# A change to a kernel

A Trainium2 kernel in Tile for eight cores. Each change is traced through the code before it is run; then its result is given, and at the end why.

## The inputs

From the reference program:

~~~python
kernel_name = 'mk_conv_preact_d1_conv_nhwc64_5c4015'
_drawn_inputs = setup_float32
def setup_float32(seed: int = 0):
    np.random.seed(seed)
    _w = jnp.asarray
    def _rec_inputs():
        import jax
        import jax.numpy as jnp
        _gk = jax.random.key(0)
        x = -0.0004039 + 1 * jax.random.normal(jax.random.fold_in(_gk, 1), (1, 512, 384, 64), jnp.float32)
        return x
    x = _rec_inputs()
    def _L0_conv_setup():
        import jax, jax.numpy as jnp
        import numpy as np
        INF = 1000000000.0
        EPS = 1e-05
        def layer_norm(x, g, b):
            mu = jnp.mean(x, axis=-1, keepdims=True)
            var = jnp.mean(jnp.square(x - mu), axis=-1, keepdims=True)
            return (x - mu) * jax.lax.rsqrt(var + EPS) * g + b
        key = jax.random.key(0)
        ks = jax.random.split(key, 12)
        B, S, N = (1, 512, 384)
        c_in, c_hid, c_z, H = (64, 32, 128, 8)
        d = c_hid * H
        sc = lambda fan: 1.0 / np.sqrt(fan)
        return {'m': jax.random.normal(ks[0], (B, S, N, c_in), jnp.float32), 'z': jax.random.normal(ks[1], (B, N, N, c_z), jnp.float32), 'mask': jnp.ones((B, N, N), jnp.float32), 'gamma_m': jnp.ones((c_in,), jnp.float32), 'beta_m': jnp.zeros((c_in,), jnp.float32), 'gamma_z': jnp.ones((c_z,), jnp.float32), 'beta_z': jnp.zeros((c_z,), jnp.float32), 'w_z': jax.random.normal(ks[2], (c_z, H), jnp.float32) * sc(c_z), 'b_z': jnp.zeros((H,), jnp.float32), 'w_v': jax.random.normal(ks[3], (c_in, d), jnp.float32) * sc(c_in), 'b_v': jnp.zeros((d,), jnp.float32), 'w_g': jax.random.normal(ks[4], (c_in, d), jnp.float32) * sc(c_in), 'b_g': jnp.zeros((d,), jnp.float32), 'w_o': jax.random.normal(ks[5], (d, c_in), jnp.float32) * sc(d), 'b_o': jnp.zeros((c_in,), jnp.float32)}
    _L0_conv_all = _L0_conv_setup()
    _L0_conv_in = {k: v for k, v in _L0_conv_all.items() if k in ('z', 'mask', 'gamma_m', 'beta_m', 'gamma_z', 'beta_z', 'w_z', 'b_z', 'w_v', 'b_v', 'w_g', 'b_g', 'w_o', 'b_o', )}
    del _L0_conv_all
    return {
        "x": x,
        "L0_conv_z": _L0_conv_in["z"],
        "L0_conv_mask": _L0_conv_in["mask"],
        "L0_conv_gamma_m": _L0_conv_in["gamma_m"],
        "L0_conv_beta_m": _L0_conv_in["beta_m"],
        "L0_conv_gamma_z": _L0_conv_in["gamma_z"],
        "L0_conv_beta_z": _L0_conv_in["beta_z"],
        "L0_conv_w_z": _L0_conv_in["w_z"],
        "L0_conv_b_z": _L0_conv_in["b_z"],
        "L0_conv_w_v": _L0_conv_in["w_v"],
        "L0_conv_b_v": _L0_conv_in["b_v"],
        "L0_conv_w_g": _L0_conv_in["w_g"],
        "L0_conv_b_g": _L0_conv_in["b_g"],
        "L0_conv_w_o": _L0_conv_in["w_o"],
        "L0_conv_b_o": _L0_conv_in["b_o"],
    }
def setup_float32(seed=0):
    import zlib
    import numpy as np
    out = dict(_drawn_inputs(seed))
    spreads = {'L0_conv_gamma_m': (1.0, 0.6),
     'L0_conv_beta_m': (0.0, 0.1),
     'L0_conv_gamma_z': (1.0, 0.6),
     'L0_conv_beta_z': (0.0, 2.0),
     'L0_conv_b_z': (0.0, 2.0),
     'L0_conv_b_v': (0.0, 0.1),
     'L0_conv_b_g': (0.0, 2.0),
     'L0_conv_b_o': (0.0, 0.1)}
    factors = {}
    for name, (base, spread) in spreads.items():
        noise = np.random.default_rng([zlib.crc32(name.encode()), seed]).standard_normal(out[name].shape)
        drawn = base * np.exp(spread * noise) if base else spread * noise
        out[name] = jnp.asarray(drawn.astype(out[name].dtype))
    for name, factor in factors.items():
        out[name] = (out[name] * factor).astype(out[name].dtype)
    return out
def setup_inputs():
    return {k: jnp.asarray(v).astype(jnp.bfloat16) for k, v in setup_float32(0).items()}
~~~

## The kernel

This version passes the check below. Parts that the changes do not touch are left out, as marked.

~~~python
from contextlib import ExitStack
import ml_dtypes
import numpy as np
from concourse import mybir
from concourse.libnrt import ArmIdentity
from concourse.replica_groups import get_dma_mask_from_physical
BF = mybir.dt.bfloat16
F32 = mybir.dt.float32
I32 = mybir.dt.int32
ET = mybir.EngineType
AF = mybir.ActivationFunctionType
OP = mybir.AluOpType
AX = mybir.AxisListType
S = 64
N = 384
NQ = 48
H = 8
SBUF_CHUNKS = 1
CHUNKS = [4] * 10 + [2] * 10
ROWS = 2
VBUFS = 6
LOOKAHEAD = 1
RBS = {10: 2, 18: 3}
EARLY = 2
GRAM = (0, 3)
FILL = (2, 2, 1, 1, 1, 1, 1, 0)
ZFREE = 3
BNC = [u for u in range(8) if u not in GRAM]
NOSYNC = mybir.DependencyInfo(mybir.DependencyClass.NoSync, mybir.DependencyReason.DATA)
def input_shard_spec():
    c = ("core_a", "core_b", "hbm")
    return {
        "x": (None, c, None, None),
        "L0_conv_z": (None, c, None, None),
        "L0_conv_mask": (None, c, None),
    }
class Plan:
    LAT = 0.15
    def __init__(self, rings):
        self.ops, self.rings = [], {r: (n, []) for r, n in rings.items()}
    def op(self, prio, engs, fn, deps=(), takes=None, at=0.0):
        o = {"prio": prio, "engs": engs, "fn": fn, "deps": list(deps), "takes": takes, "users": [], "end": None, "at": at, "n": len(self.ops)}
        self.ops.append(o)
        return o
    def use(self, holder, *ops):
        holder["users"] += ops
    def run(self, tune=()):
        for n, p, e in tune:
            o = self.ops[n]
            o["prio"] = p
            if e:
                o["engs"] = {e: o["engs"][e]}
        free, todo, order = {}, list(self.ops), []
        while todo:
            cand = []
            for o in todo:
                if any(d["end"] is None for d in o["deps"]):
                    continue
                t = max([o["at"]] + [d["end"] + (0.0 if "PE" in o["engs"] and "PE" in d["engs"] else self.LAT) for d in o["deps"]])
                if o["takes"]:
                    n, held = self.rings[o["takes"]]
                    if len(held) >= n:
                        old = held[-n]
                        if any(u["end"] is None for u in old["users"]):
                            continue
                        t = max([t] + [u["end"] + self.LAT for u in old["users"]])
                e, d = min(o["engs"].items(), key=lambda ed: max(t, free.get(ed[0], 0.0)) + ed[1])
                cand.append((max(t, free.get(e, 0.0)), o, e, d))
            assert cand, "no operation can start"
            t0 = min(c[0] for c in cand)
            e0 = min((c for c in cand if c[0] <= t0 + 1e-9), key=lambda c: c[1]["prio"])[2]
            t, o, e, d = min((c for c in cand if c[2] == e0 and c[0] <= t0 + 0.1), key=lambda c: (c[1]["prio"], c[1]["n"]))
            o["end"] = free[e] = t + d
            if o["takes"]:
                self.rings[o["takes"]][1].append(o)
            todo.remove(o)
            order.append((t, len(order), o, e))
# ... lines 78 to 110 stand in the diff
def kernel(tc, ins, outs):
    nc = tc.nc
    out = outs[0]
    x = ins["x"]
    z = ins["L0_conv_z"]
    mask = ins["L0_conv_mask"]
    arms = _arm_of_logical()
    P64 = np.eye(64) - 1.0 / 64
    P128 = np.eye(128) - 1.0 / 128
    idx = np.arange(128)
    grp = ((idx[:, None] % 64) // 2 == (idx[None, :] % 64) // 2) / 32.0
    pbd = np.kron(np.eye(2), P64)
    pdup = np.concatenate([np.concatenate([P64, P64], 1)] * 2, 0)
    cf = np.concatenate([P128, grp, pbd, pdup], 1).astype(np.float32)
    hot = np.zeros((128, 2, 32))
    for par in range(2):
        for uh in range(2):
            hot[64 * uh:64 * uh + 64, par, 2 * par + uh] = 1.0 / 64
    onesz = np.zeros((128, 4, 32))
    for s_ in range(4):
        onesz[:, s_, 8 * s_:8 * s_ + 8] = 1.0 / 128
    spread = np.zeros((128, 2, 2, 128))
    for hf in range(2):
        for mi2 in range(2):
            for uh in range(2):
                for par in range(2):
                    spread[64 * hf + 32 * mi2 + 2 * par + uh, mi2, uh, 64 * par:64 * par + 64] = 1.0
    cb = np.concatenate([a.reshape(128, -1) for a in (hot, onesz, spread)], 1).astype(ml_dtypes.bfloat16)
    cf_t = nc.inline_tensor(cf, name="tab_f32")
    cb_t = nc.inline_tensor(cb, name="tab_bf16")
    with ExitStack() as st:
        cp = st.enter_context(tc.sbuf_pool(name="consts", bufs=1))
        big = st.enter_context(tc.sbuf_pool(name="big", bufs=1))
        vp = st.enter_context(tc.sbuf_pool(name="vp", bufs=VBUFS))
        lp = st.enter_context(tc.sbuf_pool(name="lp", bufs=2))
        gp = st.enter_context(tc.sbuf_pool(name="gp", bufs=2))
        psB = st.enter_context(tc.psum_pool(name="psB", bufs=2))
        ps0 = ExitStack()
        psC = ps0.enter_context(tc.psum_pool(name="psC", bufs=3))
        psM = ps0.enter_context(tc.psum_pool(name="psM", bufs=1))
        def bank(name, dt=F32, w=512):
            return psM.tile([128, w], dt, tag="m1", name=name)
        def accbank(name):
            return psC.tile([128, 512], F32, tag="acc", name=name)
        def bank2(name, dt=F32, w=512):
            return psB.tile([128, 2, w], dt, tag="b2", name=name)
        def vtile(name):
            return vp.tile([128, 3072], BF, tag="v", name=name)
        def col(name):
            return ins["L0_conv_" + name][:].rearrange("(p o) -> p o", o=1)
        nc.scalar.preload_act_table_set("natural_log_exp_and_others")
        identt = cp.tile([128, 128], BF, name="ident")
        nc.gpsimd.memset(identt[:], 0.0)
        nc.gpsimd.affine_select(out=identt[:], in_=identt[:], compare_op=OP.not_equal, fill=1.0, base=0,
                                pattern=[[-1, 128]], channel_multiplier=1)
        ident = identt[:]
        XC = 8
        xa = []
        for i in range(S // XC):
            t = big.tile([96, XC * 256], BF, tag=f"xa{i}", name="xa")
            nc.sync.dma_start(out=t[:].rearrange("p (s f) -> p s f", s=XC),
                              in_=x[0, i * XC:(i + 1) * XC].rearrange("s (p j) c -> p s (j c)", j=4))
            xa.append(t[:].rearrange("p (s j c) -> p s j c", s=XC, j=4))
        vecs = cp.tile([128, 9], BF, name="vecs")
        wz = cp.tile([128, 8], BF, name="wz")
        wvg = cp.tile([64, 512], BF, name="wvg")
        wo = cp.tile([128, 2, 64], BF, name="wo")
        bo = cp.tile([128, 64], BF, name="bo")
        mk = cp.tile([128, 3, N], BF, name="mk")
        cfs = cp.tile([128, 512], F32, name="cfs")
        cbs = cp.tile([128, cb.shape[1]], BF, name="cbs")
        nc.sync.dma_start(out=wz[:], in_=ins["L0_conv_w_z"][:, :])
        nc.sync.dma_start(out=cfs[:], in_=cf_t[:, :])
        nc.sync.dma_start(out=cbs[:], in_=cb_t[:, :])
        nc.sync.dma_start(out=wvg[:, 0:256], in_=ins["L0_conv_w_v"][:, :])
        nc.sync.dma_start(out=wvg[:, 256:512], in_=ins["L0_conv_w_g"][:, :])
        nc.gpsimd.dma_start(out=vecs[:, 2:3], in_=col("gamma_z"))
        nc.gpsimd.dma_start(out=vecs[0:64, 0:1], in_=col("gamma_m"))
        nc.gpsimd.dma_start(out=vecs[0:64, 1:2], in_=col("beta_m"))
        nc.gpsimd.dma_start(out=vecs[:, 3:4], in_=col("beta_z"))
# ... lines 191 to 205 left out
        lrows = [t[64 * t_:64 * t_ + 64] for t in lasts for t_ in range(2)]
        cc = st.enter_context(tc.collective(
            replica_groups=[list(range(8))],
            shared_outs=[stats_all[:]] + [w_all[:, g_] for g_ in range(3)] + [t[:] for t in stag] + lrows,
# ... lines 210 to 216 left out
        for g_ in range(3):
            for t_ in range(4):
                nc.sync.dma_start(out=mk[32 * t_:32 * t_ + 32, g_, :],
                                  in_=mask[0, 16 * g_:16 * g_ + 16, :].rearrange("(s t o) k -> t s o k", t=4, o=1)[t_].to_broadcast([4, 8, N]))
        st.enter_context(tc.manual_schedule(engines={ET.PE, ET.Activation, ET.DVE, ET.Pool, ET.SP}))
# ... lines 222 to 257 left out
        def setup_mask(g_):
            def f(e):
                nc.gpsimd.tensor_scalar(out=mt[:, g_, :], in0=mk[:, g_, :], scalar1=-1.0, scalar2=1e9, op0=OP.add, op1=OP.mult)
# ... lines 261 to 317 left out
        def gsum(u4):
            def f(e):
                if u4 == GRAM[0]:
                    tl["gsum"] = accbank("gsum")
                for t_ in range(4):
                    nc.tensor.matmul(tl["gsum"][32 * t_:32 * t_ + 32, 0:512], one32[:],
                                     xa[u4][:, 2 * t_:2 * t_ + 2, :, :].rearrange("p s j c -> p (s j c)"), start=(u4 == GRAM[0]), stop=(u4 == GRAM[-1]))
# ... lines 325 to 467 left out
        def v_evac(m, half, e="ACT"):
            dst = vq[m][:, :, half * 2:half * 2 + 2, :].rearrange("p b a d -> p b (a d)")
            pv = tl["pv", m, half]
            if e == "DVE":
# ... lines 472 to 490 left out
        def v_part(m, half):
            v_mm(m, half)
            v_evac(m, half, "ACT" if half else "DVE")
        def vunits(m):
            return [lambda: lnmul(m)] + [lambda h_=h_: v_part(m, h_) for h_ in range(3)]
        wmine = [cp.tile([128, 3, H, 16], BF, name=f"wmine{g_}") for g_ in range(3)]
        zst = ExitStack()
        zp = zst.enter_context(tc.sbuf_pool(name="zp", bufs=4))
        zs = zst.enter_context(tc.sbuf_pool(name="zs", bufs=2))
        zTs, sqz, accs, lgt = {}, {}, {}, {}
        def ztrans(c):
            def f(e):
                zt = zts[c // 2][:].rearrange("p (q j c) -> p q j c", q=8, j=3)
                pz = tl["pz", c] = bank2("pz", BF, 1024)
                for q_ in range(4):
                    for j in range(3):
                        o_ = (q_ % 2) * 384 + j * 128
                        for g in range(4):
                            nc.tensor.transpose(pz[32 * g:32 * g + 32, q_ // 2, o_:o_ + 128], zt[:, (c % 2) * 4 + q_, j, 32 * g:32 * g + 32], ident)
            return f
        def zcopy(c):
            def f(e):
                zTs[c] = zp.tile([128, 4, N], BF, name="zT")
                dst, src = zTs[c][:].rearrange("p (a b) n -> p a (b n)", a=2), tl["pz", c][:, :, 0:768]
                if e == "DVE":
# ... lines 516 to 519 left out
        def zsquare(c):
            def f(e):
# ... lines 522 to 524 left out
                else:
                    eng = nc.vector if e == "DVE" else nc.gpsimd
                    eng.tensor_tensor(out=sqz[c][:], in0=zTs[c][:], in1=zTs[c][:], op=OP.mult)
            return f
        def zmm(which, c):
            def f(e):
                g_, c4 = c // 4, c % 4
                for w_ in which:
                    if c4 == 0:
                        accs[w_, g_] = accbank("z" + w_)
                    lhs, rhs = {"l": (wzp, zTs), "m": (onesz_s, zTs), "e": (onesz_s, sqz)}[w_]
                    for t_ in range(4):
                        nc.tensor.matmul(accs[w_, g_][32 * t_:32 * t_ + 32, 0:N], lhs[:, c4, :], rhs[c][:, t_, :], start=(c4 == 0), stop=(c4 == 3))
            return f
        softc = {}
        def soft(g_):
            d = {}
            def zs_t(k, tag=None, w=N, dt=F32):
                d[k] = zs.tile([128, w], dt, tag=tag or k, name=k, **({"bufs": 1} if k in ("lgc", "lg", "lg2", "ex", "dg") else {}))
                return d[k]
            def m2(e):
                nc.scalar.activation(out=zs_t("m2")[:], in_=accs["m", g_][:, 0:N], func=AF.Square)
            def va(e):
                nc.vector.tensor_tensor(out=zs_t("zva")[:], in0=accs["e", g_][:, 0:N], in1=d["m2"][:], op=OP.subtract)
# ... lines 549 to 552 left out
            def plc(e):
                zs_t("lgc")
                if e == "ACT":
                    nc.scalar.copy(out=d["lgc"][:], in_=accs["l", g_][:, 0:N])
                else:
                    nc.vector.tensor_copy(out=d["lgc"][:], in_=accs["l", g_][:, 0:N])
            def lg(e):
                nc.vector.tensor_tensor(out=zs_t("lg")[:], in0=d["lgc"][:], in1=d["rz"][:], op=OP.mult)
            def lg2(e):
                nc.vector.scalar_tensor_tensor(out=zs_t("lg2")[:], in0=d["lg"][:], scalar=bz[:], in1=mt[:, g_, :].rearrange("p (n j) -> p j n", j=3),
                                               op0=OP.add, op1=OP.add)
            def nmx(e):
                nc.vector.tensor_reduce(out=zs_t("nmx", w=1)[:], in_=d["lg2"][:], axis=AX.X, op=OP.max, negate=True)
            def ex(e):
                zs_t("ex", dt=BF)
                zs_t("sm", w=1)
                nc.scalar.activation(out=d["ex"][:].rearrange("p (n j) -> p j n", j=3), in_=d["lg2"][:].rearrange("p (j n) -> p j n", j=3), func=AF.Exp, bias=d["nmx"][:], accum_out=d["sm"][:])
            def wn(e):
                nc.vector.reciprocal(out=zs_t("rs", w=1)[:], in_=d["sm"][:])
                nc.vector.tensor_scalar(out=zs_t("dg", w=128, dt=BF)[:], in0=ident, scalar1=d["rs"][:], scalar2=None, op0=OP.mult)
            def pw(e):
                d["pw"] = bank("pw")
                for kt in range(3):
                    nc.tensor.matmul(d["pw"][:, kt * 128:kt * 128 + 128], d["ex"][:, kt * 128:kt * 128 + 128], d["dg"][:], start=True, stop=True)
            def wm(e):
                for kt in range(3):
                    nc.vector.tensor_copy(
                        out=wmine[g_][:, kt].rearrange("p h (s t) -> p t s h", t=4),
                        in_=d["pw"][:, kt * 128:kt * 128 + 128].rearrange("p (t s h) -> p t s h", t=4, s=4))
            def bcast(e):
                n_ = cc.remote_dma_broadcast_einops(
                    w_all[:, g_].rearrange("p r a b c -> p r (a b c)"), wmine[g_][:].rearrange("p a b c -> p (a b c)"),
                    remote_sem=cc.sems[1 + g_], repeat="R p f -> S p R f")
                cc.wait_inc(cc.sems[1 + g_], n_, acquire=[w_all[:, g_]])
            softc[g_] = plc
            return [("ACT", .37, m2), ("DVE", .47, va), ("ACT", .51, ln), ("ACT", .41, rz), ("DVE", .47, lg), ("DVE", .40, lg2),
                    ("DVE", .47, nmx), ("ACT", .60, ex), ("DVE", .30, wn), ("PE", .28, pw), ("DVE", .60, wm), ("POOL", .40, bcast)]
        gts = {}
        def gate_mm(pr, hg):
            if pr not in gts:
                gts[pr] = gp.tile([128, 2, 2, N], BF, name="g", bufs=3)
            pgt = tl["pgt", pr, hg] = bank2("pgt")
            for par in range(2):
                nc.tensor.matmul(pgt[:, par, 0:N], weff[64 * par:64 * par + 64, 256 + 128 * hg:384 + 128 * hg],
                                 xT[64 * par:64 * par + 64, pr, :], start=True, stop=True)
        def gate_act(pr, hg):
            nc.scalar.activation(out=gts[pr][:, hg], in_=tl["pgt", pr, hg][:, :, 0:N], func=AF.Sigmoid, bias=b0[:, 2 + hg:3 + hg])
        plan = Plan({"b2": 2, "m1": 1, "acc": 3, "zT": 4, "sqz": 4, "sq": 7})
        P, U = plan.op, plan.use
        spool = P(1, {"POOL": 1.5}, setup_pool, at=13.0)
        xs_, xe_, xtr_ = [], [], []
        for u4 in range(8):
            t_ = P(0, {"PE": 1.1}, xtrans(u4), at=3.4 + 1.2 * u4, takes="b2")
            xtr_.append(t_)
            e_ = P(0, {"ACT": 1.45}, xevac(u4), [t_])
            U(t_, e_)
            xe_.append(e_)
            if u4 in BNC:
                xs_.append(P(0, {"DVE": 0.47 * 4}, xstat(u4), [e_]))
        g_ = []
        for u4 in GRAM:
            g_.append(P(0.05, {"PE": 1.1}, gram(u4), g_[-2:-1], at=3.6 + 1.2 * u4))
            g_.append(P(0.05, {"PE": 0.3}, gsum(u4), g_[-2:-1], at=3.6 + 1.2 * u4))
        gd_ = P(0.1, {"DVE": 0.28}, gdiag, g_[-2:-1])
        gr_ = P(0.1, {"DVE": 0.65}, gred, g_[-1:])
        gt_ = P(0.1, {"PE": 0.1}, gtot, [gr_], takes="m1")
        gc_ = P(0.1, {"DVE": 0.1}, gcopy, [gt_])
        U(gt_, gc_)
        xm = P(0, {"DVE": 0.75}, xmine, xs_ + [gd_, gc_])
        xsnd = P(0, {"POOL": 0.5}, xsend, [xm])
        P(2, {"POOL": 1.2}, wload, [xsnd])
        snet = P(0, {"NET": 2.4}, lambda e: None, [xsnd])
        zq_ = [None] * ZFREE
        for c8 in range(ZFREE, 6):
            zq_.append(P(0, {"ZQ": 2.35 if zq_[-1] else 3.1}, lambda e: None, [zq_[-1] or xsnd]))
        spe = P(1, {"PE": 0.3}, setup_pe, [spool], takes="m1", at=14.0)
        sev = P(1, {"DVE": 0.5}, setup_evac, [spe])
        U(spe, sev)
        smask = [P(0.9, {"POOL": 0.4}, setup_mask(g_), at=26.0) for g_ in range(3)]
        a_ = P(0.95, {"PE": 1.2}, setup_wc, [sev], takes="m1", at=15.0)
        swc = P(0.95, {"ACT": 0.48}, setup_wc2, [a_, xe_[7]])
# ... lines 634 to 640 stand in the diff
            U(t_, c_)
            q_ = P(1.1, {"ACT": 1.39, "DVE": 0.88, "POOL": 3.06}, zsquare(c), [c_], takes="sqz")
            g_ = c // 4
            pre = [E_[4 * g_ - 1], softs[g_ - 1]["plc"], softs[g_ - 1]["m2"]] if c % 4 == 0 and c else [xtr_[-1], gd_]
# ... lines 645 to 652 stand in the diff
                softs = {}
            if c % 4 == 3:
                steps = soft(g_)
                pc_ = P(0.4, {"DVE": 0.47, "ACT": 0.42}, softc[g_], [l_])
                prev, named = [l_], {"plc": pc_}
                for k_, (eng, dur, fn) in enumerate(steps):
                    extra = {1: [E_[c]], 4: [pc_], 5: [smask[g_]]}.get(k_, [])
                    o_ = P(0.5, {eng: dur}, fn, prev + extra, takes="m1" if eng == "PE" else None)
                    if eng == "DVE" and k_ == 10:
                        U(pw_, o_)
                    if eng == "PE":
                        pw_ = o_
                    named[fn.__name__] = o_
                    prev = [o_]
                softs[g_] = named
        g1 = P(0.6, {"DVE": 0.17}, gn1, [snet])
        g2 = P(0.6, {"PE": 0.1}, gn2, [g1], takes="m1")
        g3 = P(0.6, {"DVE": 0.6}, gn3, [g2])
        U(g2, g3)
        g4 = P(0.6, {"ACT": 0.5}, gn4, [g3])
        g5 = P(0.6, {"DVE": 0.3}, gn5, [g4])
        g6 = P(0.6, {"PE": 0.1}, gn6, [g5], takes="m1")
        g7 = P(0.6, {"DVE": 0.1}, gn7, [g6])
        U(g6, g7)
        g8 = P(0.7, {"DVE": 0.4}, gn8, [g4, swc])
        rs_ = []
        for mg in range(EARLY):
            sq_ = []
            for mi in range(4):
                m = 4 * mg + mi
                x_ = P(2 + mg, {"PE": 0.35}, ln_xc(m), [g5], takes="b2")
                q_ = P(2 + mg, {"ACT": 0.79}, ln_sq(m), [x_, g7], takes="sq")
                U(x_, q_)
                sq_.append(q_)
                if m >= LOOKAHEAD:
                    P(4, {"POOL": 2.2}, lambda e, m=m: shift(m), [x_])
            v_ = P(2 + mg, {"PE": 0.6}, ln_var(mg), sq_, takes="m1")
            for q_ in sq_:
                U(q_, v_)
            r_ = P(2 + mg, {"ACT": 0.88}, ln_rstd(mg), [v_])
            U(v_, r_)
            rs_.append(r_)
        nets = [P(0, {"NET": 2.6}, lambda e: None, [softs[g_]["bcast"]]) for g_ in range(3)]
        netw = nets[2]
        tab = P(4.6, {"ACT": 1.28}, lambda e: nc.scalar.preload_act_table_set("sigmoid_and_others"), rs_ + [softs[g_]["ex"] for g_ in range(3)])
        evs = []
        for m in range(LOOKAHEAD):
            b_ = P(4.5 + m / 8, {"PE": 0.5}, lambda e, m=m: ln_bc(m), [rs_[m // 4]], takes="b2")
            x_ = P(4.5 + m / 8, {"DVE": 0.93}, lambda e, m=m: ln_mul(m), [b_])
            U(b_, x_)
            for h_ in range(3):
                a_ = P(4.5 + m / 8, {"PE": 0.4}, lambda e, m=m, h_=h_: v_mm(m, h_), [x_, g8, zt_all[2 * m + 1]], takes="b2")
                c_ = P(4.5 + m / 8, {"ACT": 0.91, "DVE": 1.1}, lambda e, m=m, h_=h_: v_evac(m, h_, e), [a_])
                U(a_, c_)
                evs.append(c_)
            if m == 0:
                gt_ = []
                for hg in range(2):
                    a_ = P(4.6, {"PE": 0.3}, lambda e, hg=hg: gate_mm(0, hg), [x_, g8], takes="b2")
                    gt_.append(P(4.6, {"ACT": 0.8}, lambda e, hg=hg: gate_act(0, hg), [a_, tab]))
                    U(a_, gt_[-1])
        first = P(0, {"PE": 0.01}, lambda e: None, nets + evs[:3] + gt_[:1])
        for d_ in (rs_[0], rs_[1], x_, evs[0]):
            P(9, {"PE": 0.43}, lambda e: filler(1, e), [d_, softs[2]["plc"], softs[2]["va"]])
        plan.run(TUNE)
        zst.close()
        ps0.close()
        psA = st.enter_context(tc.psum_pool(name="psA", bufs=4))
        def bank(name):
            return psA.tile([128, 512], F32, tag="a1", name=name)
        ap = st.enter_context(tc.sbuf_pool(name="ap", bufs=2))
        def send(ch, ost):
            sc = CHUNKS[ch]
            s0 = sum(CHUNKS[:ch])
            in_sbuf = ch >= len(CHUNKS) - SBUF_CHUNKS
            for arm in tc.SwitchCoreId([ET.Pool, ET.SP], n=128):
                r = arm.logical % 8
                root = arms[arm.logical - r]
                if r != 0:
                    cc.remote_dma(stag[ch][:, r - 1:r, :] if in_sbuf else stag[ch][r].rearrange("u p f -> p u f"), ost[:],
                                  remote_sem=cc.sems[4 + ch], pid=root.pa.pnc, routing_id=root.pa.rid,
                                  dma_engine_mask=get_dma_mask_from_physical(arm.pa.phys, root.pa.phys))
                else:
                    cc.wait_entry_barrier(synchronizes=[stag[ch][:]])
                    n = sum(get_dma_mask_from_physical(arms[arm.logical + k].pa.phys, arm.pa.phys).bit_count() for k in range(1, 8))
                    nc.sync.dma_start(out=out[0, s0:s0 + sc].rearrange("(u t) (p j) c -> (t p) u (j c)", t=2, j=6), in_=ost[:])
                    cc.wait_inc(cc.sems[4 + ch], n, acquire=[stag[ch][:]])
                    if in_sbuf:
                        nc.sync.dma_start(
                            out=out[0].rearrange("(r s) (p j) c -> (s p) r (j c)", r=8, j=6)[64 * s0:64 * s0 + 128, 1:8, :],
# ... lines 743 to 747 left out
        def send_rows(pr, ost, ts):
            i = 2 * (pr - 32 + ROWS)
            for arm in tc.SwitchCoreId([ET.Pool, ET.SP], n=128):
# ... lines 751 to 757 left out
                for t_ in ts:
                    sem = cc.sems[4 + len(CHUNKS) + i + t_]
                    if r != 0:
                        cc.remote_dma(lrows[i + t_][:, r - 1, :], ost[64 * t_:64 * t_ + 64, :],
                                      remote_sem=sem, pid=root.pa.pnc, routing_id=root.pa.rid,
                                      dma_engine_mask=get_dma_mask_from_physical(arm.pa.phys, root.pa.phys))
                    else:
                        cc.wait_inc(sem, n, acquire=[lrows[i + t_]])
                        nc.sync.dma_start(out=out[0].rearrange("(r s) (p j) c -> p s r (j c)", r=8, j=6)[:, 2 * pr + t_, 1:8, :], in_=lrows[i + t_])
# ... lines 767 to 851 left out
        extra, lus = [], []
# ... lines 853 to 858 left out
        for pr in range(32):
# ... lines 860 to 864 left out
            if pr % 2 == 0 and pr // 2 + LOOKAHEAD < 16:
                extra += vunits(pr // 2 + LOOKAHEAD)
# ... lines 867 to 869 left out
            for par in range(2):
                if extra or lus or par == 0:
                    gate(pr + 1, par)
                    if par == 0 and not (extra or lus):
                        gate(pr + 1, 1)
                if extra:
                    extra.pop(0)()
# ... lines 877 to 894 left out
~~~

## The check

Each version is built for the chip and then run in the instruction-level simulator with its race detector on. The run must end, and the outputs must be finite and agree with the reference within bounds. A version can fail by a data race, a semaphore race, a deadlock, NaN or inf, wrong values, a read of memory that it has not written, or a refusal by the build. The simulator fills memory that was never written with NaN and refuses most reads of bytes that still belong to an earlier tile. Tile gives a tile its slot at its first write; tiles of one tag take their slots in the order in which the code first writes them, while other ready work may be reordered; a deadlock over slots is found when the kernel is built. The race detector takes semaphore waits and drains, with what follows from them, as order. Queue order serves between TensorE's matmuls and transposes, except in the row-tile case below; on another engine it does not order a compute instruction's write after an earlier compute instruction's read, whatever the distance. It also counts as data races, when nothing orders them, two engines on one PSUM bank and 32-partition quadrant, reads included; two matmuls from different row tiles of one tiling mode into one bank and quadrant; and two Pool instructions in which different Q7 cores both read or both write the same 16 partitions, the cores being counted from each operand's start partition. A wait on an engine's compute instruction covers its earlier compute instructions. Most reads of SBUF or PSUM bytes last written under another tensor's name are refused, padding included.

## Change 1, to the kernel above

~~~diff
--- before.py
+++ after.py
@@ -78,33 +78,34 @@
         for t, _, o, e in sorted(order, key=lambda r: r[:2]):
             o["fn"](e)
 TUNE = (
-    (0, 13.6, None), (1, 0.81, None), (2, 0.08, None), (3, 2.75, None), (4, 4.18, None), (5, 1.88, None), (6, 1.97, None), (7, 7.31, None),
-    (8, 0.17, None), (9, 19.22, None), (11, 12.33, None), (12, 7.3, None), (13, 1.49, None), (14, 6.57, None), (15, 1.85, None), (16, 1.64, None),
-    (17, 3.93, None), (18, 17.99, None), (19, 2.51, None), (20, 2.56, None), (21, 2.56, None), (22, 7.13, None), (23, 9.16, None), (24, 11.51, None),
-    (25, 23.31, None), (26, 11.36, None), (27, 2.15, None), (28, 5.88, None), (29, 8.95, None), (30, 19.56, None), (32, 1.99, None),
-    (33, 0.47, None), (34, 13.08, None), (35, 8.26, None), (36, 28.17, None), (37, 4.01, None), (38, 7.24, None), (39, 0, None), (40, 1.85, None),
-    (41, 13.52, None), (42, 16.97, None), (43, 20.33, None), (44, 0, None), (45, 0, None), (46, 7.21, None), (47, 35.17, 'ACT'), (48, 8.43, None),
-    (49, 3.86, None), (50, 2.05, None), (51, 7.62, None), (52, 2.15, 'DVE'), (53, 15.69, None), (54, 0.76, None), (55, 0, None), (56, 13.68, 'ACT'),
-    (57, 2.56, 'POOL'), (58, 18.47, None), (59, 16.83, None), (60, 2.04, None), (61, 24.44, None), (62, 0, None), (63, 0, None), (64, 4.01, None),
-    (65, 14.52, 'DVE'), (66, 8.6, None), (67, 1.64, None), (68, 21.05, None), (69, 13.69, None), (70, 14.13, None), (71, 24.49, None),
-    (72, 20.44, None), (73, 3.88, None), (74, 17.12, None), (75, 15.4, None), (76, 0.91, None), (77, 0.51, None), (78, 0.18, None), (79, 2.04, None),
-    (80, 19, 'ACT'), (81, 3.39, None), (82, 17.94, None), (83, 18.25, None), (84, 13.79, 'DVE'), (85, 13.77, 'POOL'), (86, 20.61, None),
-    (87, 9.63, None), (88, 13.43, None), (89, 18.48, None), (90, 24.21, None), (91, 1.4, None), (92, 12.68, None), (93, 0.07, None),
-    (94, 2.47, 'ACT'), (95, 16.49, None), (96, 10.42, None), (97, 14.07, None), (98, 18.98, 'DVE'), (99, 13.04, None), (100, 9.83, None),
-    (101, 34.22, None), (102, 0.68, None), (103, 6.99, None), (104, 11.46, None), (105, 15.17, None), (106, 0, None), (107, 2.38, None),
-    (108, 0.1, None), (109, 9.41, None), (110, 7.01, None), (111, 16.53, None), (112, 21.73, 'DVE'), (113, 1.46, 'POOL'), (114, 0.02, None),
-    (115, 0.66, None), (116, 10.63, None), (117, 15.26, 'DVE'), (118, 20.51, 'ACT'), (119, 20.61, None), (120, 15.69, None), (121, 2.25, None),
-    (122, 1.77, 'DVE'), (123, 7.48, None), (124, 15.39, None), (125, 20.35, None), (126, 5.78, None), (127, 7.93, None), (128, 0.14, 'DVE'),
-    (129, 0.87, None), (130, 1.58, None), (131, 19.9, None), (132, 0.54, None), (133, 11.59, None), (134, 2.45, None), (135, 18.93, None),
-    (136, 19.61, None), (137, 25.8, None), (138, 15.39, None), (139, 21.74, None), (140, 0.62, None), (141, 1.68, None), (142, 13.43, None),
-    (143, 3.45, None), (144, 18.07, None), (145, 9.12, None), (146, 4.48, None), (147, 15.33, None), (148, 2.86, None), (149, 17.97, None),
-    (150, 0, None), (151, 1.35, None), (152, 11.73, None), (153, 16.58, None), (154, 0.49, None), (155, 6.34, None), (156, 1.23, None),
-    (157, 21.24, None), (158, 2.51, None), (159, 2.58, None), (160, 13.47, None), (161, 3.49, None), (162, 16.56, None), (163, 0.6, None),
-    (164, 18.15, None), (165, 11.7, None), (166, 3.04, None), (167, 9.88, None), (168, 28.21, None), (169, 18.93, None), (170, 20.42, None),
-    (171, 8.41, None), (172, 16.57, None), (173, 19.91, None), (174, 2.91, None), (175, 10.36, None), (176, 2.49, None), (177, 3.08, None),
-    (178, 13.73, None), (179, 1.56, None), (180, 11.42, None), (181, 0.61, None), (182, 18.05, None), (183, 2.06, None), (184, 10.67, None),
-    (185, 5.99, None), (186, 1.4, 'DVE'), (187, 0.51, None), (188, 0, None), (189, 2.6, None), (190, 0, 'ACT'), (191, 15.89, None),
-    (192, 9.06, None), (193, 16.55, None), (194, 14.58, None), (195, 0.63, None),
+    (0, 14.23, None), (1, 4.37, None), (2, 5.88, None), (3, 11.29, None), (4, 27.47, None), (5, 11.85, None), (6, 11.61, None), (7, 13.85, None),
+    (8, 9.71, None), (9, 18.87, None), (10, 14.48, None), (11, 14.29, None), (12, 13.88, None), (13, 11.35, None), (14, 9.81, None),
+    (15, 24.45, None), (16, 10.61, None), (17, 9.76, None), (18, 12.16, None), (19, 30.6, None), (20, 0.01, None), (21, 7.28, None),
+    (22, 18.68, None), (23, 30.62, None), (24, 1.35, None), (25, 15.01, None), (26, 11.39, None), (27, 14.98, None), (28, 0.51, None),
+    (30, 27.16, None), (31, 5.6, None), (32, 15.45, None), (33, 11.35, None), (34, 14.71, None), (35, 10.92, None), (36, 3.45, None),
+    (37, 7.21, None), (38, 9.39, None), (39, 0, None), (40, 14.48, None), (41, 12.45, None), (42, 11.3, None), (43, 30.81, None), (44, 9.84, None),
+    (45, 9.7, None), (46, 27.81, 'ACT'), (47, 12.53, 'ACT'), (48, 11.49, None), (49, 2.52, None), (50, 19.72, None), (51, 30.14, None),
+    (52, 12.44, None), (53, 27.63, None), (54, 9.77, None), (55, 2.57, None), (56, 11.85, 'DVE'), (57, 11.83, None), (58, 11.8, None),
+    (59, 0.02, None), (60, 3.66, None), (61, 11.85, None), (62, 31.33, 'DVE'), (63, 8.76, None), (64, 19.98, None), (65, 14.52, 'DVE'),
+    (66, 10.27, None), (67, 11.35, None), (68, 7.13, None), (69, 12.56, None), (70, 18.65, None), (71, 14.31, None), (72, 10.3, None),
+    (73, 15, None), (74, 1.03, None), (75, 11.54, None), (76, 0, None), (77, 9.26, None), (78, 8.52, None), (79, 2.53, 'ACT'), (80, 3.13, 'ACT'),
+    (81, 16.96, None), (82, 15.82, None), (83, 9.21, None), (84, 14.06, 'DVE'), (85, 29.25, 'POOL'), (86, 11.53, None), (87, 9.22, None),
+    (88, 5.63, None), (89, 7.34, 'DVE'), (90, 14.34, None), (91, 3.6, None), (92, 13.45, None), (93, 8.2, None), (94, 11.71, None),
+    (95, 7.11, 'ACT'), (96, 2.17, None), (97, 27.62, None), (98, 12.5, 'ACT'), (99, 31.92, None), (100, 14.47, None), (101, 19.56, None),
+    (102, 0.66, None), (103, 28.21, None), (104, 10.2, None), (105, 15.04, None), (106, 8, None), (107, 9.69, None), (108, 11.26, None),
+    (109, 11.25, None), (110, 7.31, None), (111, 9.84, None), (112, 16.72, 'DVE'), (113, 3.37, 'ACT'), (114, 7, None), (115, 12.86, None),
+    (116, 1.74, None), (117, 19.73, 'DVE'), (118, 10.7, 'DVE'), (119, 13.96, None), (120, 11.16, None), (121, 11.06, None), (122, 10.28, 'DVE'),
+    (123, 11.77, 'DVE'), (124, 11.35, None), (125, 12.37, None), (126, 7.25, None), (127, 9.04, 'DVE'), (128, 28.51, 'POOL'), (129, 11.94, None),
+    (130, 11.95, None), (131, 12.31, 'DVE'), (132, 12.51, None), (133, 7.92, None), (134, 11.91, None), (135, 2.44, None), (136, 14.25, None),
+    (137, 3.97, None), (138, 12.32, None), (139, 2.02, None), (140, 2.17, None), (141, 25.89, None), (142, 9.69, None), (143, 14.88, None),
+    (144, 4.28, None), (145, 7.63, None), (146, 8.92, None), (147, 27.71, None), (148, 13.68, None), (149, 0, None), (150, 20.04, None),
+    (151, 12.42, None), (152, 14.51, None), (153, 3.41, None), (154, 10.62, None), (155, 3.63, None), (156, 31.37, None), (157, 1.23, None),
+    (158, 3.57, None), (159, 11.13, None), (160, 13.88, None), (161, 30.66, None), (162, 27.56, None), (163, 20.03, None), (164, 6.71, None),
+    (165, 17.3, None), (166, 30.38, None), (167, 27.62, None), (168, 12.13, None), (169, 24.46, None), (170, 14.35, None), (171, 14.87, None),
+    (172, 28.22, None), (173, 14.61, None), (174, 7.37, None), (175, 27.64, None), (176, 5.51, None), (177, 10.62, None), (178, 11.78, None),
+    (179, 7.31, None), (180, 14.86, None), (181, 32.03, None), (182, 24.49, None), (183, 13.5, None), (184, 30.37, None), (185, 15.15, None),
+    (186, 1.31, 'ACT'), (187, 18.65, None), (188, 19.62, 'DVE'), (189, 7.77, None), (190, 9.83, None), (191, 28.46, None), (192, 9.49, None),
+    (193, 29.15, None), (194, 11.45, None), (195, 3.65, None),
 )
 def _arm_of_logical():
     return {a.logical: a for a in (ArmIdentity(k, n=128) for k in range(128))}
@@ -634,7 +635,7 @@
         U(a_, swc)
         E_, zl_, zt_all = {}, {}, []
         for c in range(12):
-            t_ = P(1, {"PE": 0.9}, ztrans(c), [xe_[min(7, 4 + c)]] + ([zq_[c // 2]] if zq_[c // 2] else []),
+            t_ = P(1, {"PE": 0.82}, ztrans(c), [xe_[min(7, 4 + c)]] + ([zq_[c // 2]] if zq_[c // 2] else []),
                    takes="b2", at=17 + 2.4 * (c // 2))
             zt_all.append(t_)
             c_ = P(1, {"DVE": 0.87, "ACT": 1.35}, zcopy(c), [t_], takes="zT")
@@ -645,8 +646,8 @@
             epre = [softs[g_ - 1]["va"]] if c % 4 == 0 and c else [gr_]
             if c % 4:
                 pre = [l_]
-            l_ = P(1.2, {"PE": 0.55}, zmm("lm", c), [c_, sev] + pre)
-            E_[c] = P(1.3, {"PE": 0.3}, zmm("e", c), [q_, l_] + ([E_[c - 1]] if c % 4 else epre))
+            l_ = P(1.2, {"PE": 0.42}, zmm("lm", c), [c_, sev] + pre)
+            E_[c] = P(1.3, {"PE": 0.22}, zmm("e", c), [q_, l_] + ([E_[c - 1]] if c % 4 else epre))
             U(c_, q_, l_)
             U(q_, E_[c])
             if c == 0:
~~~

### Trace

1. Hunks in order.
 - Hunk 1 replaces `TUNE`: priorities and forced engines of plan operations 0 to 195. It alters the order in which closures are called, hence queue order and the order of first writes for tags `b2`, `m1`, `acc`, zT, sqz and the `zs` tags.
 - Hunk 2 lowers the modelled cost of `ztrans` from 0.9 to 0.82.
 - Hunk 3 lowers `zmm("lm")` to 0.42 and `zmm("e")` to 0.22. No closure's code and no shape changes.

2. Do the `TUNE` indices name existing operations and legal engines? Counting `P(...)`:
 - 0 is spool; 1 to 22 are the eight x groups (u4 0 and 3 have no xstat); 23 to 26 are gram and gsum; 27 to 34 run from gdiag to snet.
 - 35 to 37 are the three zq; 38 and 39 are spe and sev; 40 to 42 are smask; 43 and 44 are setup_wc and setup_wc2.
 - Each c then has five operations: 45 to 64, then soft 65 to 77, 78 to 97, soft 98 to 110, 111 to 130, soft 131 to 143.
 - g1 to g8 are 144 to 151, the early LN 152 to 178, nets 179 to 181, tab 182, and the tail 183 to 195, where 195 is `first`.

 Forced engines: 46 `ACT` is zcopy(0) and 47 `ACT` zsquare(0). 62 `DVE`, 85 `POOL` and 128 `POOL` are zsquare. 65 `DVE`, 98 `ACT` and 131 `DVE` are plc. 186 `ACT` and 188 `DVE` are v_evac. Each key stands in its dictionary, so `o["engs"][e]` has no KeyError. The Pool ones square SBUF tiles (`in0=zTs[c][:]`), so the Trainium skill's PSUM page, which bars GpSimd from PSUM, is respected.

3. Can a priority break a declared dependency? `if any(d["end"] is None for d in o["deps"]): continue` keeps an operation out until its producers are placed, and `t` is at least their end. The final sort is by start time, so every declared producer is called first. Declared edges hold whatever the numbers; undeclared ones remain.

4. Matmul accumulation. Is `start` still first? gsum(3) has `g_[-2:-1]`, which is gsum(0); gram(3) has gram(0). `l_` chains through `pre = [l_]` and E through `E_[c - 1]`. Each accumulator has its own bank, and the four groups inside gsum, zl, zm or ze write different 32-partition quadrants, so no group's start clears another's bits. This closes.

5. Tag `acc` has three banks, and no printed operation takes the plan's `acc` ring, so order matters. gram(0) now has priority 30.6 and gsum(0) 1.35 (before: 9.16 and 11.51). xtrans(0) occupies PE from 3.4 to 4.5. At 4.5 gsum(0) wins and is called before gram(0). If gram also takes an `acc` bank (its lines are left out), gsum is first written ahead of gram, and zl, zm and ze after both.

 The declared edges guard zl and zm by `gd_` and ze by `gr_`, which now fit the reverse order. Does lm(0) on PE then wait for gred in a cycle? By hand:
 - gsum(0) 4.5 to 4.8, xtrans(1) to 5.9, gram(0) to 7.0, xtrans(2) to 8.1, gsum(3) 8.1 to 8.4.
 - gred, at priority 0.51, runs on DVE after xstat(1), near 9.6.
 - lm(0) needs sev, whose spe needs the `m1` bank from gcopy (priority 27.16), so it falls near 20.

 gsum(3) stands ahead of lm(0) on PE and gred long before it on DVE. The wait is satisfied, and Tile supplies it from the slot release. This closes.

6. xevac(0) and xevac(3) feed xT, but `xs_` covers only `BNC`. Can ln_xc be called before them? xtrans(3) at 18.87 moves to last among the xtrans, near 14.9 to 16.0, with its xevac at about 16.2. ztrans takes `b2` twice and more afterwards, and the ring demands `old["users"]` ended, so xevac(3) is placed long before ln_xc, which follows snet. This closes.

7. Tags `b2` and `m1`: all takers are PE operations, so plan order and call order agree, and each holder has its reader in `U`. pw gets wm at `k_ == 10`, and 75 is pw, 76 is wm. These close.

8. wload falls from priority 0.47 to 11.35. What it writes is left out. It follows `xsnd`, near 22. Pool is then free apart from squares and masks, so it still runs soon. Nothing printed reads its bytes earlier.

9. Tags `lgc`, `lg`, `lg2`, `ex` and `dg` have `bufs` 1. plc(g) has only `[l_]`. Can plc(1) be called before lg(0) has freed `lgc`? On ACT, plc(1) is 12.5 and rz(0) is 12.56. lg(0) needs rz(0), so plc(1) ahead of rz(0) would close a cycle.
 - xm ends near 21.4, xsend near 22, so zq 3 ends near 25.2 and ztrans(6), ztrans(7) come after.
 - l_7 falls near 28.2, and plc(1) near 28.8 or later.
 - zsquare(3) at 31.33 fills a DVE gap near 25.8, E(3) near 27, va, ln, and rz(0) near 28.4.

 The margin is a few tenths, on the right side by this hand estimate. The estimate does not fix ACT's occupation exactly.

10. The same for g = 2: plc(2), DVE, 12.31, against lg(1), DVE, 28.21. If plc(2) came first, it would wait on an instruction behind it in its own queue. m2(1), priority 31.92, gates both l_8 and va(1). After its end T, lg(1) is ready near T + 1.84. l_8 to l_11 cost 4 × 0.42 on PE plus latency, so plc(2) is ready near T + 2.0 at the earliest, and later if ztrans(10) and ztrans(11) wait for zq 5 near 30. A busy DVE at that moment would let plc(2) pass lg(1). The printed lines leave this possible but do not show it happening.

11. Later `lg2` and `ex` reuse: lg2(1) follows rz(1), which follows E_7; nmx(0) and ex(0) belong to a chain started about five microseconds earlier. No inversion shows. zT and sqz are guarded by `U(c_, q_, l_)` and `U(q_, E_[c])`.

12. Weighing. Row tiles apart, no data race can come from order alone here, since Tile builds its waits from the accesses. The main fault class in reach is a slot cycle over one-buffer tags, D, and steps 9 and 10 find it narrowly avoided on estimates, not excluded. The riskiest moved access is plc writing `lgc` ahead of the earlier lg; its protection is the chain through `pre = [E_[4 * g_ - 1], softs[g_ - 1]["plc"], softs[g_ - 1]["m2"]]`, which delays l_ of the next group. The forecast is a pass, with a deadlock as the main alternative.

Verdict before the run: it passes the check (chance of passing: 66 in 100).

### Result

The version deadlocked.

~~~text
concourse.bass_interp.DeadlockException: Deadlock detected!
Tile lgc_1259 (needed by I-1260, InstTensorCopy from kernel.py::557) is waiting for a slot of tag 'lgc' (without tag= or offset=, a tile's tag is its name) of pool 'zs' (bufs=1); all of that tag's slots are held by lgc_1079.
Tile pz_1338 (needed by I-1339, InstMatmult from kernel.py::510) is waiting for a slot of tag 'b2' of pool 'psB' (bufs=2); all of that tag's slots are held by xc_1223, xc_1326.
If the tiles on a line above must be live at the same time, raise bufs= for their tag or give some of them another tag.
Core 0, ins I-1313, InstActivation from kernel.py::404 deadlocked waiting for instruction I-1260, InstTensorCopy from kernel.py::557 to start in instruction I-1313
Core 0, ins I-1325, InstActivation from kernel.py::553 deadlocked waiting for instruction I-1313, InstActivation from kernel.py::404 to start in instruction I-1325
Core 0, ins I-1332, InstActivation from kernel.py::547 deadlocked waiting for instruction I-1325, InstActivation from kernel.py::553 to start in instruction I-1332
Core 0, ins I-1335, InstTensorTensor from kernel.py::561 deadlocked waiting for instruction I-1325, InstActivation from kernel.py::553 to complete in instruction I-1335
Core 0, ins I-1337, InstActivation from kernel.py::404 deadlocked waiting for instruction I-1332, InstActivation from kernel.py::547 to start in instruction I-1337
Core 0, ins I-1337, InstActivation from kernel.py::404 deadlocked waiting for instruction I-1313, InstActivation from kernel.py::404 to start in instruction I-1337
Core 0, ins I-1340, InstMatmult from kernel.py::510 deadlocked waiting for instruction I-1339, InstMatmult from kernel.py::510 to start in instruction I-1340
Core 0, ins I-1341, InstMatmult from kernel.py::510 deadlocked waiting for instruction I-1340, InstMatmult from kernel.py::510 to start in instruction I-1341
Core 0, ins I-1342, InstMatmult from kernel.py::510 deadlocked waiting for instruction 
~~~

## Trying a fix

Step 9's cycle: I-1260, `plc(1)` on ACT, wants `lgc_1259` while `lgc_1079` awaits I-1335, `lg(0)`, which needs I-1325, likely `rz(0)`, queued behind I-1260. The `pz_1338` line follows from it; the message is cut. Declared slot edges cure it, step 10's case and the other one-buffer tags.

~~~diff
--- before.py
+++ after.py
@@ -655,8 +655,10 @@
             if c % 4 == 3:
                 steps = soft(g_)
-                pc_ = P(0.4, {"DVE": 0.47, "ACT": 0.42}, softc[g_], [l_])
+                pc_ = P(0.4, {"DVE": 0.47, "ACT": 0.42}, softc[g_], [l_] + ([softs[g_ - 1]["lg"]] if g_ else []))
                 prev, named = [l_], {"plc": pc_}
                 for k_, (eng, dur, fn) in enumerate(steps):
                     extra = {1: [E_[c]], 4: [pc_], 5: [smask[g_]]}.get(k_, [])
+                    if g_ and k_ in (4, 5, 7, 8):
+                        extra = extra + [softs[g_ - 1][{4: "lg2", 5: "ex", 7: "pw", 8: "pw"}[k_]]]
                     o_ = P(0.5, {eng: dur}, fn, prev + extra, takes="m1" if eng == "PE" else None)
                     if eng == "DVE" and k_ == 10:
~~~

`plc(g)` is now called after `lg(g - 1)`, and each writer of `lg`, `lg2`, `ex` and `dg` after the previous group's last reader. All new edges point to an earlier group, so the plan has no cycle, and no tile is added. Later operations may move in the greedy plan; an undeclared order in left-out closures, or a second deadlock hidden by this one, is the remaining risk. Chance of passing: 83 in 100.

The patched version passed the check.

The run confirms that the build no longer deadlocks and that the check passes; no chip ran it. The `plc` edge cures the fault and keeps all three hunks. The `plc` edge and the edges for `lg`, `lg2`, `ex` and `dg` were run only together; that the `plc` edge alone removes this cycle follows from the code, since `lg` of group 0 is called after `rz` of group 0. That I-1325 is `rz(0)` also follows: `lg` reads only `lgc` and `rz`, and an activation that stands behind I-1260 cannot be the `plc` of group 0. That the `pz_1338` line "follows from it" is only likely: it rests on left-out line 404. The `acc` ring, which no printed operation takes, still needs the same care.

## Why change 1 failed

The rule, from the check, is that tiles of one tag are first written in the order in which the code writes them, and that a cycle over slots stops the build. For a tag with `"bufs": 1` the next writer therefore must not stand in its engine's queue ahead of a reader of the old tile, or ahead of anything that such a reader waits for. No declared edge ensured this for `lgc`. In the original `TUNE`, operation 98 was on DVE at 18.98, with `lg` (70) at 14.13 on the same engine, so it could not stand ahead of `rz` on ACT.

On a chip. The build stops while the instructions are being ordered, so no program exists and nothing reaches a chip.

The trace in hindsight. Step 9 found the exact pair, priorities and cycle, then set it aside on "The margin is a few tenths, on the right side". It assumed ACT would be free, while admitting that its occupation was not fixed.

From the end T of E(3), with `LAT` 0.15, `rz` is ready at T + 1.43 at the earliest, and `plc` of group 1 at about T + 1.83. One `zcopy` at 1.35 on ACT, or a late `va` on DVE, can remove that lead, and where both are then ready 12.5 wins over 12.56. The messages show an activation from left-out line 404, I-1313, queued between `plc` and `rz`; they do not show what held `rz` back in the plan. Running the printed plan would have shown the order.

Step 10, whose T is the end of `m2` of group 1, gave `lg` ready at T + 1.84, which is when `rz` ends; with `LAT` it is 1.99, against about 1.98 for `plc` of group 2. That inversion is possible but was not shown. The patched version's new edge also rules it out.

Step 12 credited `pre`, but `pre` holds neither `rz` nor `lg`.

To carry over. When priorities or engines of a manually ordered plan change, check for every tag whose slots the plan does not track, one-buffer tags first, that the declared edges keep the writer that reuses a slot from queueing ahead of the old tile's readers and of what those readers wait for. A declared edge from the last reader is enough; a lead of a few tenths in modelled time is not.
